# A change to a kernel

A Trainium2 kernel in raw Bass. Each change is traced through the code before it is run; then its result is given, and at the end why.

## The inputs

From the reference program:

~~~python
kernel_name = 'mk_conv_seq_d2_conv_nchw128_r4_f4dc82'
~~~

The reference program's inputs, by name, type and shape:

~~~text
x: float32 [32, 32, 16, 16]
L0_conv_ln1_w: float32 [32]
L0_conv_ln2_w: float32 [32]
L0_conv_dw_w: float32 [16, 1, 3, 3]
L0_conv_dw_b: float32 [16]
L0_conv_qkvl_w: float32 [32, 16, 1, 1]
L0_conv_qkvl_b: float32 [32]
L0_conv_fc1_w: float32 [128, 32, 1, 1]
L0_conv_fc1_b: float32 [128]
L0_conv_pos_w: float32 [128, 1, 3, 3]
L0_conv_pos_b: float32 [128]
L0_conv_fc2_w: float32 [32, 128, 1, 1]
L0_conv_fc2_b: float32 [32]
L1_conv_Wq: float32 [32, 32]
L1_conv_bq: float32 [32]
L1_conv_Wk: float32 [32, 32]
L1_conv_bk: float32 [32]
L1_conv_Wv: float32 [32, 32]
L1_conv_bv: float32 [32]
~~~

## The kernel

This version passes the check below. Parts that the changes do not touch are left out, as marked.

~~~python
from contextlib import ExitStack
import concourse.bass as bass
from concourse import mybir
ALU = mybir.AluOpType
ACT = mybir.ActivationFunctionType
F32 = mybir.dt.float32
AX_X = mybir.AxisListType.X
P = 128
C = 32
G = P // C
B = 32
SIDE = 16
NPIX = SIDE * SIDE
HALVES = 2
BH = B // G // HALVES
COLS = BH * NPIX
BANK = 512
NB = COLS // BANK
C2, C4 = C // 2, C // 4
HID = 128
ROW = SIDE + 1
PROWS = (SIDE + 2) * BH + 1
PADDED = PROWS * ROW
INNER = BH * ROW + 1
ROWS = SIDE * BH
TOK = COLS // P
PAIRS = BH // 2
CLASSES = 4
POOLED = NPIX // 4
BATCH_ORDER = [0, 2, 1, 3]
LN_EPS = 1e-5
TAPS = [(dy, dx) for dy in (-1, 0, 1) for dx in (-1, 0, 1)]
CENTRE = 4
ATTN_PE_TAPS = [4, 0, 1, 2]
ATTN_DVE_TAPS = [t for t in range(9) if t not in ATTN_PE_TAPS]
MLP_PE_TAPS = [0, 1, 2]
MLP_DVE_TAPS = [t for t in range(9) if t not in MLP_PE_TAPS]
def columns(sizes):
    at, out = 0, {}
    for name, n in sizes:
        out[name] = (at, at + n)
        at += n
    return out, at
FIRST_COLS, FIRST_N = columns([("centre", P), ("ident", P), ("mean", G), ("ln1_w", 1), ("ln2_w", 1)])
SECOND_COLS, SECOND_N = columns([
    ("attn_taps", P * len(ATTN_PE_TAPS)), ("attn_w", 9), ("attn_b", 1), ("qk_w", 2 * G * C4),
    ("qk_brow", 2 * G * C4), ("ones", P), ("pool", CLASSES * P), ("keep", P), ("is_v", 1),
])
THIRD_COLS, THIRD_N = columns([
# ... lines 50 to 53 left out
def build(nc, x_in, first_in, second_in, third_in, out):
    with ExitStack() as ctx:
        def sb(name, shape):
            return ctx.enter_context(nc.sbuf_tensor(name, shape, F32))
        def sem(name):
            return ctx.enter_context(nc.semaphore(name))
        ps = ctx.enter_context(nc.psum_tensor("ps", [P, 8, BANK], F32))
# ... lines 61 to 63 left out
        third = sb("third", [P, THIRD_N])
        padded = sb("padded", [P, HALVES * (1 + G), PADDED])
        acc = sb("acc", [P, HALVES * G, COLS])
        var_tok = sb("var_tok", [P, 2, HALVES, TOK * G])
        rstd_tok = sb("rstd_tok", [P, 2, HALVES, TOK * G])
        norm_parity = acc[:, 4:6, :].rearrange("p h (k n) -> p h k n", k=CLASSES)
        rstd_wide = acc[:, 6:8, :]
        eps_col = sb("eps_col", [P, 1])
        qk_tok = sb("qk_tok", [P, HALVES, PAIRS * CLASSES * 2 * G * C4])
        kf = sb("kf", [P, HALVES, PAIRS, P])
# ... lines 74 to 83 left out
        X = sb("X", [P, HALVES, COLS])
# ... lines 85 to 91 left out
        def c1(name):
            return first[:, FIRST_COLS[name][0]:FIRST_COLS[name][1]]
        def c2(name):
            return second[:, SECOND_COLS[name][0]:SECOND_COLS[name][1]]
        def c3(name):
            return third[:, THIRD_COLS[name][0]:THIRD_COLS[name][1]]
        def big(H, n=NB):
            return ps[:, 4 * H:4 * H + n, :]
        def small(H, which):
            return ps[:, 4 * H + NB + which, :]
        def tap_view(buf, tap, bank=None):
            dy, dx = TAPS[tap]
            off = INNER + dy * BH * ROW + dx
            n = ROWS if bank is None else ROWS // NB
            off += 0 if bank is None else bank * n * ROW
            return padded[:, buf, off:off + n * ROW].rearrange("p (r s) -> p r s", s=ROW)[:, :, 0:SIDE]
        def rows(ap):
            return ap.rearrange("p (r s) -> p r s", s=SIDE)
        def by_batch(ap):
            return ap.rearrange("p (y b s) -> p b y s", b=BH, s=SIDE)
        x_loaded = [sem(f"x_loaded{H}") for H in range(HALVES)]
        first_loaded, second_loaded, third_loaded = sem("first_loaded"), sem("second_loaded"), sem("third_loaded")
        dve_zeroed, pool_zeroed = sem("dve_zeroed"), sem("pool_zeroed")
        parity_split, skip_ready = sem("parity_split"), sem("skip_ready")
        centred, squared, var_ready = sem("centred"), sem("squared"), sem("var_ready")
        std_ready, rstd_ready, rstd_spread, normed = (
            sem("std_ready"), sem("rstd_ready"), sem("rstd_spread"), sem("normed"))
        attn_conv_pe, qk_proj, qk_gelu, k_pooled = (
            sem("attn_conv_pe"), sem("qk_proj"), sem("qk_gelu"), sem("k_pooled"))
        q_pooled, q_scaled, att_scores, att_exp_in, att_exp = (
            sem("q_pooled"), sem("q_scaled"), sem("att_scores"), sem("att_exp_in"), sem("att_exp"))
        att_placed, att_turned, mix_ready, attn_conv, attn_gelu, mixed, res1_ready = (
            sem("att_placed"), sem("att_turned"), sem("mix_ready"), sem("attn_conv"), sem("attn_gelu"),
            sem("mixed"), sem("res1_ready"))
        fc1_done, hid_gelu, conv_pe, conv_read, conv_done, conv_gelu, fc2_done, X_ready = (
            sem("fc1_done"), sem("hid_gelu"), sem("conv_pe"), sem("conv_read"), sem("conv_done"),
            sem("conv_gelu"), sem("fc2_done"), sem("X_ready"))
        q_proj, q_ready, k_proj, k_ready, v_proj, v_ready = (
            sem("q_proj"), sem("q_ready"), sem("k_proj"), sem("k_ready"), sem("v_proj"), sem("v_ready"))
        scores_done, max_ready, exp_done, v_scaled, av_done, y_ready, stored = (
            sem("scores_done"), sem("max_ready"), sem("exp_done"), sem("v_scaled"), sem("av_done"),
            sem("y_ready"), sem("stored"))
# ... lines 134 to 136 left out
        def _(sp):
            sp.dma_start(first[:, :], first_in).then_inc(first_loaded, 16)
            for H in range(HALVES):
                sp.dma_start(x[:, H, :], x_in[:, H * COLS:(H + 1) * COLS]).then_inc(x_loaded[H], 16)
            sp.dma_start(second[:, :], second_in).then_inc(second_loaded, 16)
            sp.dma_start(third[:, :], third_in).then_inc(third_loaded, 16)
            for beta in range(HALVES * BH):
                sp.wait_ge(y_ready, beta + 1)
                sp.dma_start(out[:, beta * NPIX:(beta + 1) * NPIX], y_out[:, beta, :]).then_inc(stored, 16)
            sp.wait_ge(stored, 16 * HALVES * BH)
        @block.gpsimd
        def _(pool):
            pool.memset(kf[:, :, :, :], 0.0).then_inc(pool_zeroed, 1)
            pool.memset(att_blocks[:, :, :, :], 0.0).then_inc(pool_zeroed, 1)
            pool.wait_ge(third_loaded, 16)
            for H in range(HALVES):
                pool.wait_ge(res1_ready, H + 1)
                pool.tensor_scalar(skip[:, H, :].rearrange("p (b y s) -> p b y s", b=BH, s=SIDE),
                                   by_batch(res1[:, H, :]), c3("fc2_b"), None, ALU.add).then_inc(skip_ready, 1)
        @block.tensor
        def _(pe):
            def centre(ln, H, src):
                for n in range(NB):
                    last = pe.matmul(big(H)[:, n, :], c1("centre"), src[:, H, n * BANK:(n + 1) * BANK],
                                     start=True, stop=True)
                last.then_inc(centred, 1)
            def variance(ln, H):
                pe.wait_ge(squared, HALVES * ln + H + 1)
                for t in range(TOK):
                    last = pe.matmul(small(H, 1)[:, t * G:(t + 1) * G], acc[:, 2 + H, t * P:(t + 1) * P],
                                     c1("mean"), start=True, stop=True)
                last.then_inc(var_ready, 1)
            def spread(ln, H):
                pe.wait_ge(rstd_ready, HALVES * ln + H + 1)
                for t in range(TOK):
                    last = pe.matmul(big(H)[:, t * P // BANK, t * P % BANK:t * P % BANK + P],
                                     rstd_wide[:, H, t * P:(t + 1) * P], c1("ident"),
                                     start=True, stop=True)
                last.then_inc(rstd_spread, 1)
            pe.wait_ge(first_loaded, 16)
            for H in range(HALVES):
                pe.wait_ge(x_loaded[H], 16)
                centre(0, H, x)
            for H in range(HALVES):
                variance(0, H)
            for H in range(HALVES):
                spread(0, H)
            pe.wait_ge(second_loaded, 16)
            pe.wait_ge(dve_zeroed, 4)
            for H in range(HALVES):
                pe.wait_ge(parity_split, H + 1)
# ... lines 188 to 196 left out
                last.then_inc(qk_proj, 1)
                pe.wait_ge(normed, H + 1)
                for n in range(NB):
                    for i, tap in enumerate(ATTN_PE_TAPS):
# ... lines 201 to 221 left out
            for H in range(HALVES):
                pe.wait_ge(att_placed, H + 1)
                for b in range(BH):
                    last = pe.transpose(small(H, 0)[:, b * P:(b + 1) * P], att_blocks[:, H, b, :], c1("ident"))
                last.then_inc(att_turned, 1)
            for H in range(HALVES):
                pe.wait_ge(mix_ready, H + 1)
                pe.wait_ge(attn_gelu, H + 1)
                for s, b in enumerate(BATCH_ORDER):
                    at = b * NPIX
                    last = pe.matmul(big(H)[:, at // BANK, at % BANK:at % BANK + NPIX], mix_w[:, H, s, :],
                                     by_batch(acc[:, H, :])[:, b, :, :], start=True, stop=True)
                last.then_inc(mixed, 1)
            for H in range(HALVES):
                pe.wait_ge(res1_ready, H + 1)
                centre(1, H, res1)
            for H in range(HALVES):
                variance(1, H)
            for H in range(HALVES):
                spread(1, H)
            pe.wait_ge(third_loaded, 16)
            TILES = HALVES * G
            def fc1(i):
                H, g = i // G, i % G
                pe.wait_ge(normed, HALVES + H + 1)
                if i >= 1:
                    pe.wait_ge(hid_gelu, i)
                lo = 64 * (g // 2)
                w = c3("fc1_w")[lo:lo + 64, (g % 2) * HID:(g % 2 + 1) * HID]
                for n in range(NB):
                    last = pe.matmul(ps[:, n, :], w, m[lo:lo + 64, H, n * BANK:(n + 1) * BANK],
                                     start=True, stop=True)
                last.then_inc(fc1_done, 1)
            def conv(i):
                pe.wait_ge(hid_gelu, i + 1)
                if i == 0:
                    pe.wait_ge(normed, 2 * HALVES)
                if i >= 2:
                    pe.wait_ge(conv_read, i - 1)
                for n in range(NB):
                    for j, tap in enumerate(MLP_PE_TAPS):
                        last = pe.matmul(ps[:, 2 + 2 * (i % 2) + n, :], c3("mlp_taps")[:, j * P:(j + 1) * P],
                                         tap_view(HALVES + i, tap, n), start=j == 0,
                                         stop=j == len(MLP_PE_TAPS) - 1)
                last.then_inc(conv_pe, 1)
# ... lines 267 to 290 left out
            fc2(1)
            def channel_proj(name, done, H, bank):
                for n in range(NB):
                    last = pe.matmul(ps[:, bank + n, :], c3(name), X[:, H, n * BANK:(n + 1) * BANK],
                                     start=True, stop=True)
                last.then_inc(done, 1)
            def value_proj(H, bank):
                for b in range(BH):
                    for jt in range(2):
                        at = (2 * b + jt) * P
                        last = pe.matmul(ps[:, bank + at // BANK, at % BANK:at % BANK + P],
                                         X[:, H, at:at + P], c3("wv"),
                                         start=True, stop=True)
                last.then_inc(v_proj, 1)
            def scores(n):
                H, b, gp = n // (2 * BH), n // 2 % BH, n % 2
                if n >= 2:
                    pe.wait_ge(exp_done, n - 1)
                for j in range(2):
                    lo = 64 * gp
                    for jt in range(2):
                        at = b * NPIX + jt * P
                        k = k_split[lo:lo + 64, j, H, at:at + P]
                        q = m[lo:lo + 64, H, b * NPIX:(b + 1) * NPIX]
                        last = pe.matmul(ps[:, 2 + 2 * (n % 2) + j, jt * NPIX:(jt + 1) * NPIX], k, q,
                                         start=True, stop=True)
                last.then_inc(scores_done, 1)
            def weighted_values(beta):
                pe.wait_ge(v_scaled, beta + 1)
                if beta >= 2:
                    pe.wait_ge(y_ready, beta - 1)
                for jt in range(2):
                    for g in range(G):
                        last = pe.matmul(ps[C * g:C * (g + 1), 6 + beta % 2, 0:NPIX], v_tok[:, beta, jt, g, :],
                                         prob[:, beta % 2, g, jt, :], start=jt == 0, stop=jt == 1)
                last.then_inc(av_done, 1)
            for H in range(HALVES):
                pe.wait_ge(X_ready, HALVES)
                if H:
                    pe.wait_ge(q_ready, 1)
                channel_proj("wq", q_proj, H, 0)
                if H == 0:
                    channel_proj("wk", k_proj, H, 2)
                    value_proj(H, 4)
                else:
                    pe.wait_ge(q_ready, 2)
                    channel_proj("wk", k_proj, H, 0)
                    pe.wait_ge(k_ready, 2)
                    value_proj(H, 0)
                pe.wait_ge(q_ready, H + 1)
                pe.wait_ge(k_ready, H + 1)
                pe.wait_ge(v_ready, H + 1)
                first_n = H * 2 * BH
                scores(first_n)
                scores(first_n + 1)
                for b in range(BH):
                    beta = H * BH + b
                    if b + 1 < BH:
                        scores(2 * beta + 2)
                        scores(2 * beta + 3)
                    weighted_values(beta)
        @block.scalar
        def _(act):
            def square(ln, H):
                act.wait_ge(centred, HALVES * ln + H + 1)
                act.activation(acc[:, 2 + H, :], big(H).rearrange("p n c -> p (n c)"),
                               ACT.Square).then_inc(squared, 1)
            def root(ln, H):
                act.wait_ge(var_ready, HALVES * ln + H + 1)
                act.activation(var_tok[:, ln, H, :], small(H, 1)[:, 0:TOK * G], ACT.Sqrt,
                               bias=eps_col[:, :]).then_inc(std_ready, 1)
            act.wait_ge(dve_zeroed, 4)
            for H in range(HALVES):
                square(0, H)
            for H in range(HALVES):
                root(0, H)
            for H in range(HALVES):
                act.wait_ge(normed, H + 1)
                whole = padded[:, H, INNER:INNER + ROWS * ROW].rearrange("p (y b s) -> p b y s", b=BH, s=ROW)
                for cl in range(CLASSES):
# ... lines 371 to 373 left out
                last.then_inc(parity_split, 1)
            act.wait_ge(second_loaded, 16)
            for H in range(HALVES):
                act.wait_ge(qk_proj, H + 1)
                act.activation(qk_tok[:, H, :], small(H, 0), ACT.Gelu).then_inc(qk_gelu, 1)
            for H in range(HALVES):
                act.wait_ge(q_pooled, H + 1)
                act.activation(qf[:, H, :, :].rearrange("p a d -> p (a d)"),
                               small(H, 1)[:, 64:64 + PAIRS * G * C4], ACT.Copy, scale=1.0 / 9.0
                               ).then_inc(q_scaled, 1)
            for H in range(HALVES):
                act.wait_ge(attn_conv, H + 1)
                act.activation(acc[:, H, :], acc[:, H, :], ACT.Gelu, bias=c2("attn_b")).then_inc(attn_gelu, 1)
            for H in range(HALVES):
                act.wait_ge(att_exp_in, H + 1)
                act.activation(att[:, H, :, :], att[:, H, :, :], ACT.Exp).then_inc(att_exp, 1)
            for H in range(HALVES):
                square(1, H)
            for H in range(HALVES):
                root(1, H)
            act.wait_ge(third_loaded, 16)
            TILES = HALVES * G
            def hidden(i):
                act.wait_ge(fc1_done, i + 1)
                act.activation(tap_view(HALVES + i, CENTRE), rows(ps[:, 0:NB, :].rearrange("p n c -> p (n c)")),
                               ACT.Gelu, bias=c3("fc1_b")).then_inc(hid_gelu, 1)
            def conv_act(i):
                act.wait_ge(conv_done, i + 1)
                act.activation(acc[:, i, :], acc[:, i, :], ACT.Gelu, bias=c3("pos_b")).then_inc(conv_gelu, 1)
            hidden(0)
            hidden(1)
# ... lines 405 to 409 left out
                conv_act(2 * pair + 1)
            def queries(H):
                act.wait_ge(q_proj, H + 1)
                act.activation(m[:, H, :], ps[:, 0:NB, :].rearrange("p n c -> p (n c)"), ACT.Identity,
                               bias=c3("bq")).then_inc(q_ready, 1)
            for H in range(HALVES):
                queries(H)
                for b in range(BH):
                    beta = H * BH + b
                    for gp in range(2):
                        n = 2 * beta + gp
                        act.wait_ge(max_ready, n + 1)
                        if gp == 0 and beta >= 2:
                            act.wait_ge(av_done, beta - 1)
                        for j in range(2):
                            for jt in range(2):
                                g = 2 * gp + j
                                last = act.activation(prob[:, beta % 2, g, jt, :],
                                                      ps[:, 2 + 2 * (n % 2) + j, jt * NPIX:(jt + 1) * NPIX],
                                                      ACT.Exp, scale=-1.0, bias=smin[:, n, 2 * j + jt:2 * j + jt + 1],
                                                      accum_out=psum_row[:, beta, jt, g:g + 1])
                        last.then_inc(exp_done, 1)
        @block.vector
        def _(dve):
            count = [0]
            def link(ins):
                count[0] += 1
                ins.then_inc(dve_chain, 1)
                dve.wait_ge(dve_chain, count[0])
            last_rows = (PROWS - 1 - BH) * ROW
            dve.memset(eps_col[:, :], LN_EPS).then_inc(dve_zeroed, 1)
            dve.memset(padded[:, :, 0:BH * ROW], 0.0).then_inc(dve_zeroed, 1)
            dve.memset(padded[:, :, last_rows:PADDED], 0.0).then_inc(dve_zeroed, 1)
            dve.memset(padded[:, :, BH * ROW:last_rows].rearrange("p n (r s) -> p n r s", s=ROW)[:, :, :, 0:1], 0.0
                       ).then_inc(dve_zeroed, 1)
            def invert(ln, H):
                dve.wait_ge(std_ready, HALVES * ln + H + 1)
                link(dve.reciprocal(rstd_tok[:, ln, H, :], var_tok[:, ln, H, :]))
                dve.tensor_copy(rstd_wide[:, H, :].rearrange("p (t c) -> p t c", c=C),
                                rstd_tok[:, ln, H, :].unsqueeze(2).to_broadcast([P, TOK * G, C])
                                ).then_inc(rstd_ready, 1)
            for H in range(HALVES):
                invert(0, H)
            for H in range(HALVES):
                dve.wait_ge(rstd_spread, H + 1)
                dve.scalar_tensor_tensor(out=tap_view(H, CENTRE), in0=rows(x[:, H, :]), scalar=c1("ln1_w"),
                                         in1=rows(big(H).rearrange("p n c -> p (n c)")), op0=ALU.mult,
                                         op1=ALU.mult).then_inc(normed, 1)
            dve.wait_ge(second_loaded, 16)
            dve.wait_ge(pool_zeroed, 1)
            def attn_taps(H):
                dve.wait_ge(attn_conv_pe, H + 1)
                dve.wait_ge(normed, H + 1)
                dve.wait_ge(dve_zeroed, 4)
                for j, tap in enumerate(ATTN_DVE_TAPS):
                    so_far = big(H).rearrange("p n c -> p (n c)") if j == 0 else acc[:, H, :]
                    ins = dve.scalar_tensor_tensor(out=rows(acc[:, H, :]), in0=tap_view(H, tap),
                                                   scalar=c2("attn_w")[:, tap:tap + 1], in1=rows(so_far),
                                                   op0=ALU.mult, op1=ALU.add)
                    if j < len(ATTN_DVE_TAPS) - 1:
                        link(ins)
                ins.then_inc(attn_conv, 1)
            def pool_keys(H):
                dve.wait_ge(qk_gelu, H + 1)
                k_cols = qk_tok[:, H, :].rearrange("p (a k w g d) -> p a w g d k", a=PAIRS, k=CLASSES, w=2, g=G)
                for pair in range(PAIRS):
                    ins = dve.tensor_reduce(
                        kf[:, H, pair, :].rearrange("p (g s) -> p g s", g=G)[:, :, C - C4:C],
                        k_cols[:, pair, 1, :, :, :], AX_X, ALU.max)
                ins.then_inc(k_pooled, 1)
            def softmax_in(H):
                dve.wait_ge(att_scores, H + 1)
                blocks = ps[:, 4 * H + NB:4 * H + NB + 2, 128:128 + PAIRS * G * C4].rearrange(
                    "p h (a g d) -> p h a g d", a=PAIRS, g=G)
                for g in range(G):
                    ins = dve.tensor_copy(
                        att[C * g:C * (g + 1), H, :, :].rearrange("p (h a) d -> p h a d", h=2),
                        blocks[C * g:C * (g + 1), :, :, g, :])
                link(ins)
                link(dve.tensor_reduce(att_max[:, H, :], att[:, H, :, :], AX_X, ALU.max))
                dve.tensor_tensor(att[:, H, :, :], att[:, H, :, :],
                                  att_max[:, H, :].unsqueeze(2).to_broadcast([P, BH, C4]), ALU.subtract
                                  ).then_inc(att_exp_in, 1)
            def softmax_out(H):
                dve.wait_ge(att_exp, H + 1)
                link(dve.tensor_reduce(att_sum[:, H, :], att[:, H, :, :], AX_X, ALU.add))
                link(dve.reciprocal(att_inv[:, H, :], att_sum[:, H, :]))
                link(dve.tensor_scalar(att_inv[:, H, :], att_inv[:, H, :], c2("is_v"), None, ALU.mult))
                for g in range(G):
                    sl = slice(C * g, C * (g + 1))
                    ins = dve.tensor_tensor(att_blocks[sl, H, :, C * (g + 1) - C4:C * (g + 1)], att[sl, H, :, :],
                                            att_inv[sl, H, :].unsqueeze(2).to_broadcast([C, BH, C4]), ALU.mult)
                ins.then_inc(att_placed, 1)
            for H in range(HALVES):
                pool_keys(H)
            attn_taps(0)
            for H in range(HALVES):
                softmax_in(H)
            attn_taps(1)
            dve.wait_ge(pool_zeroed, 2)
            for H in range(HALVES):
                softmax_out(H)
            for H in range(HALVES):
                dve.wait_ge(att_turned, H + 1)
                dve.tensor_tensor(mix_w[:, H, :, :], small(H, 0).rearrange("p (b c) -> p b c", b=BH),
                                  c2("keep").unsqueeze(1).to_broadcast([P, BH, P]), ALU.add
                                  ).then_inc(mix_ready, 1)
            for H in range(HALVES):
                dve.wait_ge(mixed, H + 1)
                dve.tensor_tensor(by_batch(res1[:, H, :]),
                                  big(H).rearrange("p n (b y s) -> p (n b) y s", y=SIDE, s=SIDE),
                                  by_batch(x[:, H, :]), ALU.add).then_inc(res1_ready, 1)
            for H in range(HALVES):
                invert(1, H)
            for H in range(HALVES):
                dve.wait_ge(rstd_spread, HALVES + H + 1)
                dve.wait_ge(res1_ready, H + 1)
                dve.scalar_tensor_tensor(out=m[:, H, :], in0=res1[:, H, :], scalar=c1("ln2_w"),
                                         in1=big(H).rearrange("p n c -> p (n c)"), op0=ALU.mult,
                                         op1=ALU.mult).then_inc(normed, 1)
            dve.wait_ge(third_loaded, 16)
            TILES = HALVES * G
            def finish_block(H):
                dve.wait_ge(fc2_done, H + 1)
                dve.wait_ge(skip_ready, H + 1)
                dve.tensor_tensor(X[:, H, :], ps[:, 6:8, :].rearrange("p n c -> p (n c)"), skip[:, H, :],
                                  ALU.add).then_inc(X_ready, 1)
            for pair in range(TILES // 2):
                if pair == 3:
                    finish_block(0)
                step = {}
                for j, tap in enumerate(MLP_DVE_TAPS):
                    for i in (2 * pair, 2 * pair + 1):
# ... lines 543 to 551 left out
                        if j == len(MLP_DVE_TAPS) - 1:
                            ins.then_inc(conv_done, 1)
                        elif j == 0:
                            ins.then_inc(conv_read, 1)
                            step[i] = conv_read, i + 1
                        else:
                            ins.then_inc(dve_chain, 1)
                            count[0] += 1
                            step[i] = dve_chain, count[0]
            finish_block(1)
            def keys_values(H):
                bank = 2 if H == 0 else 0
                dve.wait_ge(k_proj, H + 1)
                for par in range(2):
                    ins = dve.tensor_scalar(k_split[:, par, H, :], ps[:, bank:bank + NB, :].rearrange("p n c -> p (n c)"),
                                            c3("bk"), c3("minus_even" if par == 0 else "minus_odd"),
                                            ALU.add, ALU.mult)
                ins.then_inc(k_ready, 1)
                bank = 4 if H == 0 else 0
                dve.wait_ge(v_proj, H + 1)
                dve.tensor_tensor(v_tok[:, H * BH:(H + 1) * BH, :, :, :].rearrange("p b j g c -> p (b j) (g c)"),
                                  ps[:, bank:bank + NB, :].rearrange("p n (t c) -> p (n t) c", c=P),
                                  c3("bv").unsqueeze(1).to_broadcast([P, 2 * BH, P]), ALU.add).then_inc(v_ready, 1)
            def scale_values(beta):
                dve.wait_ge(exp_done, 2 * beta + 2)
                dve.wait_ge(v_ready, beta // BH + 1)
                link(dve.reciprocal(inv_row[:, beta, :, :], psum_row[:, beta, :, :]))
                v = v_tok[:, beta, :, :, :].rearrange("p j g c -> p (j g) c")
                dve.tensor_tensor(v, v, inv_row[:, beta, :, :].rearrange("p j g -> p (j g)").unsqueeze(2)
                                  .to_broadcast([P, 2 * G, C]), ALU.mult).then_inc(v_scaled, 1)
            def finish(beta):
                H, b = beta // BH, beta % BH
                dve.wait_ge(av_done, beta + 1)
                dve.tensor_tensor(y_out[:, beta, :], ps[:, 6 + beta % 2, 0:NPIX],
                                  X[:, H, b * NPIX:(b + 1) * NPIX], ALU.add).then_inc(y_ready, 1)
            for H in range(HALVES):
                keys_values(H)
                for b in range(BH):
                    beta = H * BH + b
                    for n in (2 * beta, 2 * beta + 1):
                        dve.wait_ge(scores_done, n + 1)
                        bank = 2 + 2 * (n % 2)
                        dve.tensor_reduce(smin[:, n, :], ps[:, bank:bank + 2, :].rearrange(
                            "p n (t i) -> p (n t) i", t=2), AX_X, ALU.min).then_inc(max_ready, 1)
                    if b >= 1:
                        scale_values(beta - 1)
                    if b >= 2:
                        finish(beta - 2)
                scale_values(H * BH + BH - 1)
                finish(H * BH + BH - 2)
                finish(H * BH + BH - 1)
def kernel(x, L0_conv_ln1_w, L0_conv_ln2_w, L0_conv_dw_w, L0_conv_dw_b, L0_conv_qkvl_w, L0_conv_qkvl_b,
           L0_conv_fc1_w, L0_conv_fc1_b, L0_conv_pos_w, L0_conv_pos_b, L0_conv_fc2_w, L0_conv_fc2_b,
           L1_conv_Wq, L1_conv_bq, L1_conv_Wk, L1_conv_bk, L1_conv_Wv, L1_conv_bv):
# ... lines 606 to 609 left out
    def arr(a):
        return np.asarray(a)
    def tiled(a):
        return np.tile(arr(a).reshape(-1, 1), (G, 1))
    def blocks(w):
        w = arr(w)
        out = np.zeros((P, P), f)
        for g in range(G):
            out[C * g:C * (g + 1), C * g:C * (g + 1)] = w
        return out
    def diagonal(v):
        out = np.zeros((len(v), len(v)), f)
        out[np.arange(len(v)), np.arange(len(v))] = v
        return out
    slot = np.arange(P) % C
    centre = blocks(np.eye(C, dtype=f) - f(1) / f(C))
    ident = np.eye(P, dtype=f)
    mean = np.zeros((P, G), f)
    for g in range(G):
        mean[C * g:C * (g + 1), g] = f(1) / f(C)
    side2 = SIDE // 2
    pool = np.zeros((P, CLASSES, P), f)
    for cl in range(CLASSES):
# ... lines 633 to 650 left out
    for tap in ATTN_PE_TAPS:
# ... lines 652 to 657 left out
    attn_w = np.zeros((C, 9), f)
    attn_w[:C2] = dw
    attn_b = np.concatenate([arr(L0_conv_dw_b), ball[3], ball[2]])
# ... lines 661 to 671 left out
    def side_by_side(cols, n, **parts):
        out = np.zeros((P, n), f)
        for name, (a, b) in cols.items():
            out[:, a:b] = parts[name].reshape(P, b - a)
        return out
    first = side_by_side(FIRST_COLS, FIRST_N, centre=centre, ident=ident, mean=mean,
                         ln1_w=tiled(L0_conv_ln1_w), ln2_w=tiled(L0_conv_ln2_w))
    second = side_by_side(SECOND_COLS, SECOND_N, attn_taps=np.concatenate(taps, 1), attn_w=np.tile(attn_w, (G, 1)),
                          attn_b=tiled(attn_b), qk_w=qk_w, qk_brow=qk_brow, ones=ones, pool=pool, keep=keep,
                          is_v=is_v)
    third = side_by_side(THIRD_COLS, THIRD_N, fc1_w=fc1_w, fc1_b=arr(L0_conv_fc1_b),
# ... lines 683 to 686 left out
                         bv=np.broadcast_to(np.tile(arr(L1_conv_bv), G), (P, P)),
# ... lines 688 to 691 left out
    args = [nc.dram_tensor(n, a.shape, F32, kind="ExternalInput").ap() for n, a in arrays.items()]
    args.append(nc.dram_tensor("y", (P, HALVES * COLS), F32, kind="ExternalOutput").ap())
# ... lines 694 to 698 left out
~~~

## The check

Each version is built for the chip and then run in the instruction-level simulator with its race detector on. The run must end, and the outputs must be finite and agree with the reference within bounds. A version can fail by a data race, a semaphore race, a deadlock, NaN or inf, wrong values, a read of memory that it has not written, or a refusal by the build. The simulator fills memory that was never written with NaN and refuses most reads of bytes that still belong to an earlier tile.

## Change 1, to the kernel above

~~~diff
--- before.py
+++ after.py
@@ -23,10 +23,11 @@
 PADDED = PROWS * ROW
 INNER = BH * ROW + 1
 ROWS = SIDE * BH
-TOK = COLS // P
 PAIRS = BH // 2
 CLASSES = 4
 POOLED = NPIX // 4
+GROUPS = HALVES * BH * 2
+DEEP = 3
 BATCH_ORDER = [0, 2, 1, 3]
 LN_EPS = 1e-5
 TAPS = [(dy, dx) for dy in (-1, 0, 1) for dx in (-1, 0, 1)]
@@ -41,7 +42,7 @@
         out[name] = (at, at + n)
         at += n
     return out, at
-FIRST_COLS, FIRST_N = columns([("centre", P), ("ident", P), ("mean", G), ("ln1_w", 1), ("ln2_w", 1)])
+FIRST_COLS, FIRST_N = columns([("centre", P), ("ident", P), ("mean", P), ("ln1_w", 1), ("ln2_w", 1)])
 SECOND_COLS, SECOND_N = columns([
     ("attn_taps", P * len(ATTN_PE_TAPS)), ("attn_w", 9), ("attn_b", 1), ("qk_w", 2 * G * C4),
     ("qk_brow", 2 * G * C4), ("ones", P), ("pool", CLASSES * P), ("keep", P), ("is_v", 1),
@@ -64,10 +65,8 @@
         third = sb("third", [P, THIRD_N])
         padded = sb("padded", [P, HALVES * (1 + G), PADDED])
         acc = sb("acc", [P, HALVES * G, COLS])
-        var_tok = sb("var_tok", [P, 2, HALVES, TOK * G])
-        rstd_tok = sb("rstd_tok", [P, 2, HALVES, TOK * G])
         norm_parity = acc[:, 4:6, :].rearrange("p h (k n) -> p h k n", k=CLASSES)
-        rstd_wide = acc[:, 6:8, :]
+        rstd = acc[:, 6:8, :]
         eps_col = sb("eps_col", [P, 1])
         qk_tok = sb("qk_tok", [P, HALVES, PAIRS * CLASSES * 2 * G * C4])
         kf = sb("kf", [P, HALVES, PAIRS, P])
@@ -114,14 +113,13 @@
         dve_zeroed, pool_zeroed = sem("dve_zeroed"), sem("pool_zeroed")
         parity_split, skip_ready = sem("parity_split"), sem("skip_ready")
         centred, squared, var_ready = sem("centred"), sem("squared"), sem("var_ready")
-        std_ready, rstd_ready, rstd_spread, normed = (
-            sem("std_ready"), sem("rstd_ready"), sem("rstd_spread"), sem("normed"))
+        log_ready, rstd_ready, normed = sem("log_ready"), sem("rstd_ready"), sem("normed")
         attn_conv_pe, qk_proj, qk_gelu, k_pooled = (
             sem("attn_conv_pe"), sem("qk_proj"), sem("qk_gelu"), sem("k_pooled"))
         q_pooled, q_scaled, att_scores, att_exp_in, att_exp = (
             sem("q_pooled"), sem("q_scaled"), sem("att_scores"), sem("att_exp_in"), sem("att_exp"))
-        att_placed, att_turned, mix_ready, attn_conv, attn_gelu, mixed, res1_ready = (
-            sem("att_placed"), sem("att_turned"), sem("mix_ready"), sem("attn_conv"), sem("attn_gelu"),
+        att_placed, att_turned, mix_ready, attn_sum, attn_gelu, mixed, res1_ready = (
+            sem("att_placed"), sem("att_turned"), sem("mix_ready"), sem("attn_sum"), sem("attn_gelu"),
             sem("mixed"), sem("res1_ready"))
         fc1_done, hid_gelu, conv_pe, conv_read, conv_done, conv_gelu, fc2_done, X_ready = (
             sem("fc1_done"), sem("hid_gelu"), sem("conv_pe"), sem("conv_read"), sem("conv_done"),
@@ -162,25 +160,16 @@
                 last.then_inc(centred, 1)
             def variance(ln, H):
                 pe.wait_ge(squared, HALVES * ln + H + 1)
-                for t in range(TOK):
-                    last = pe.matmul(small(H, 1)[:, t * G:(t + 1) * G], acc[:, 2 + H, t * P:(t + 1) * P],
-                                     c1("mean"), start=True, stop=True)
+                for n in range(NB):
+                    last = pe.matmul(big(H)[:, n, :], c1("mean"), acc[:, 2 + H, n * BANK:(n + 1) * BANK],
+                                     start=True, stop=True)
                 last.then_inc(var_ready, 1)
-            def spread(ln, H):
-                pe.wait_ge(rstd_ready, HALVES * ln + H + 1)
-                for t in range(TOK):
-                    last = pe.matmul(big(H)[:, t * P // BANK, t * P % BANK:t * P % BANK + P],
-                                     rstd_wide[:, H, t * P:(t + 1) * P], c1("ident"),
-                                     start=True, stop=True)
-                last.then_inc(rstd_spread, 1)
             pe.wait_ge(first_loaded, 16)
             for H in range(HALVES):
                 pe.wait_ge(x_loaded[H], 16)
                 centre(0, H, x)
             for H in range(HALVES):
                 variance(0, H)
-            for H in range(HALVES):
-                spread(0, H)
             pe.wait_ge(second_loaded, 16)
             pe.wait_ge(dve_zeroed, 4)
             for H in range(HALVES):
@@ -237,8 +226,6 @@
                 centre(1, H, res1)
             for H in range(HALVES):
                 variance(1, H)
-            for H in range(HALVES):
-                spread(1, H)
             pe.wait_ge(third_loaded, 16)
             TILES = HALVES * G
             def fc1(i):
@@ -304,15 +291,15 @@
                 last.then_inc(v_proj, 1)
             def scores(n):
                 H, b, gp = n // (2 * BH), n // 2 % BH, n % 2
-                if n >= 2:
-                    pe.wait_ge(exp_done, n - 1)
+                if n >= DEEP:
+                    pe.wait_ge(exp_done, n - DEEP + 1)
                 for j in range(2):
                     lo = 64 * gp
                     for jt in range(2):
                         at = b * NPIX + jt * P
                         k = k_split[lo:lo + 64, j, H, at:at + P]
                         q = m[lo:lo + 64, H, b * NPIX:(b + 1) * NPIX]
-                        last = pe.matmul(ps[:, 2 + 2 * (n % 2) + j, jt * NPIX:(jt + 1) * NPIX], k, q,
+                        last = pe.matmul(ps[:, 2 * (n % DEEP) + j, jt * NPIX:(jt + 1) * NPIX], k, q,
                                          start=True, stop=True)
                 last.then_inc(scores_done, 1)
             def weighted_values(beta):
@@ -324,46 +311,43 @@
                         last = pe.matmul(ps[C * g:C * (g + 1), 6 + beta % 2, 0:NPIX], v_tok[:, beta, jt, g, :],
                                          prob[:, beta % 2, g, jt, :], start=jt == 0, stop=jt == 1)
                 last.then_inc(av_done, 1)
-            for H in range(HALVES):
-                pe.wait_ge(X_ready, HALVES)
-                if H:
-                    pe.wait_ge(q_ready, 1)
-                channel_proj("wq", q_proj, H, 0)
-                if H == 0:
-                    channel_proj("wk", k_proj, H, 2)
-                    value_proj(H, 4)
-                else:
-                    pe.wait_ge(q_ready, 2)
-                    channel_proj("wk", k_proj, H, 0)
-                    pe.wait_ge(k_ready, 2)
-                    value_proj(H, 0)
-                pe.wait_ge(q_ready, H + 1)
-                pe.wait_ge(k_ready, H + 1)
-                pe.wait_ge(v_ready, H + 1)
-                first_n = H * 2 * BH
-                scores(first_n)
-                scores(first_n + 1)
-                for b in range(BH):
-                    beta = H * BH + b
-                    if b + 1 < BH:
-                        scores(2 * beta + 2)
-                        scores(2 * beta + 3)
-                    weighted_values(beta)
+            pe.wait_ge(X_ready, HALVES)
+            channel_proj("wq", q_proj, 0, 0)
+            channel_proj("wk", k_proj, 0, 2)
+            channel_proj("wq", q_proj, 1, 6)
+            pe.wait_ge(q_ready, 1)
+            channel_proj("wk", k_proj, 1, 0)
+            value_proj(0, 4)
+            pe.wait_ge(k_ready, 1)
+            value_proj(1, 2)
+            pe.wait_ge(q_ready, 2)
+            pe.wait_ge(k_ready, 2)
+            pe.wait_ge(v_ready, 2)
+            for n in range(DEEP):
+                scores(n)
+            for beta in range(HALVES * BH):
+                if 2 * beta + DEEP < GROUPS:
+                    scores(2 * beta + DEEP)
+                weighted_values(beta)
+                if 2 * beta + DEEP + 1 < GROUPS:
+                    scores(2 * beta + DEEP + 1)
         @block.scalar
         def _(act):
             def square(ln, H):
                 act.wait_ge(centred, HALVES * ln + H + 1)
                 act.activation(acc[:, 2 + H, :], big(H).rearrange("p n c -> p (n c)"),
                                ACT.Square).then_inc(squared, 1)
-            def root(ln, H):
+            def inverse_root(ln, H):
                 act.wait_ge(var_ready, HALVES * ln + H + 1)
-                act.activation(var_tok[:, ln, H, :], small(H, 1)[:, 0:TOK * G], ACT.Sqrt,
-                               bias=eps_col[:, :]).then_inc(std_ready, 1)
+                act.activation(rstd[:, H, :], big(H).rearrange("p n c -> p (n c)"), ACT.Ln,
+                               bias=eps_col[:, :]).then_inc(log_ready, 1)
+                act.wait_ge(log_ready, HALVES * ln + H + 1)
+                act.activation(rstd[:, H, :], rstd[:, H, :], ACT.Exp, scale=-0.5).then_inc(rstd_ready, 1)
             act.wait_ge(dve_zeroed, 4)
             for H in range(HALVES):
                 square(0, H)
             for H in range(HALVES):
-                root(0, H)
+                inverse_root(0, H)
             for H in range(HALVES):
                 act.wait_ge(normed, H + 1)
                 whole = padded[:, H, INNER:INNER + ROWS * ROW].rearrange("p (y b s) -> p b y s", b=BH, s=ROW)
@@ -382,15 +366,15 @@
                                small(H, 1)[:, 64:64 + PAIRS * G * C4], ACT.Copy, scale=1.0 / 9.0
                                ).then_inc(q_scaled, 1)
             for H in range(HALVES):
-                act.wait_ge(attn_conv, H + 1)
-                act.activation(acc[:, H, :], acc[:, H, :], ACT.Gelu, bias=c2("attn_b")).then_inc(attn_gelu, 1)
-            for H in range(HALVES):
                 act.wait_ge(att_exp_in, H + 1)
                 act.activation(att[:, H, :, :], att[:, H, :, :], ACT.Exp).then_inc(att_exp, 1)
             for H in range(HALVES):
+                act.wait_ge(attn_sum, len(ATTN_DVE_TAPS) * (H + 1))
+                act.activation(acc[:, H, :], acc[:, H, :], ACT.Gelu, bias=c2("attn_b")).then_inc(attn_gelu, 1)
+            for H in range(HALVES):
                 square(1, H)
             for H in range(HALVES):
-                root(1, H)
+                inverse_root(1, H)
             act.wait_ge(third_loaded, 16)
             TILES = HALVES * G
             def hidden(i):
@@ -410,10 +394,11 @@
                 conv_act(2 * pair + 1)
             def queries(H):
                 act.wait_ge(q_proj, H + 1)
-                act.activation(m[:, H, :], ps[:, 0:NB, :].rearrange("p n c -> p (n c)"), ACT.Identity,
+                act.activation(m[:, H, :], ps[:, 6 * H:6 * H + NB, :].rearrange("p n c -> p (n c)"), ACT.Identity,
                                bias=c3("bq")).then_inc(q_ready, 1)
-            for H in range(HALVES):
-                queries(H)
+            queries(0)
+            queries(1)
+            for H in range(HALVES):
                 for b in range(BH):
                     beta = H * BH + b
                     for gp in range(2):
@@ -425,7 +410,7 @@
                             for jt in range(2):
                                 g = 2 * gp + j
                                 last = act.activation(prob[:, beta % 2, g, jt, :],
-                                                      ps[:, 2 + 2 * (n % 2) + j, jt * NPIX:(jt + 1) * NPIX],
+                                                      ps[:, 2 * (n % DEEP) + j, jt * NPIX:(jt + 1) * NPIX],
                                                       ACT.Exp, scale=-1.0, bias=smin[:, n, 2 * j + jt:2 * j + jt + 1],
                                                       accum_out=psum_row[:, beta, jt, g:g + 1])
                         last.then_inc(exp_done, 1)
@@ -442,33 +427,26 @@
             dve.memset(padded[:, :, last_rows:PADDED], 0.0).then_inc(dve_zeroed, 1)
             dve.memset(padded[:, :, BH * ROW:last_rows].rearrange("p n (r s) -> p n r s", s=ROW)[:, :, :, 0:1], 0.0
                        ).then_inc(dve_zeroed, 1)
-            def invert(ln, H):
-                dve.wait_ge(std_ready, HALVES * ln + H + 1)
-                link(dve.reciprocal(rstd_tok[:, ln, H, :], var_tok[:, ln, H, :]))
-                dve.tensor_copy(rstd_wide[:, H, :].rearrange("p (t c) -> p t c", c=C),
-                                rstd_tok[:, ln, H, :].unsqueeze(2).to_broadcast([P, TOK * G, C])
-                                ).then_inc(rstd_ready, 1)
-            for H in range(HALVES):
-                invert(0, H)
-            for H in range(HALVES):
-                dve.wait_ge(rstd_spread, H + 1)
+            for H in range(HALVES):
+                dve.wait_ge(rstd_ready, H + 1)
                 dve.scalar_tensor_tensor(out=tap_view(H, CENTRE), in0=rows(x[:, H, :]), scalar=c1("ln1_w"),
-                                         in1=rows(big(H).rearrange("p n c -> p (n c)")), op0=ALU.mult,
-                                         op1=ALU.mult).then_inc(normed, 1)
+                                         in1=rows(rstd[:, H, :]), op0=ALU.mult, op1=ALU.mult
+                                         ).then_inc(normed, 1)
             dve.wait_ge(second_loaded, 16)
             dve.wait_ge(pool_zeroed, 1)
-            def attn_taps(H):
-                dve.wait_ge(attn_conv_pe, H + 1)
-                dve.wait_ge(normed, H + 1)
-                dve.wait_ge(dve_zeroed, 4)
-                for j, tap in enumerate(ATTN_DVE_TAPS):
-                    so_far = big(H).rearrange("p n c -> p (n c)") if j == 0 else acc[:, H, :]
-                    ins = dve.scalar_tensor_tensor(out=rows(acc[:, H, :]), in0=tap_view(H, tap),
-                                                   scalar=c2("attn_w")[:, tap:tap + 1], in1=rows(so_far),
-                                                   op0=ALU.mult, op1=ALU.add)
-                    if j < len(ATTN_DVE_TAPS) - 1:
-                        link(ins)
-                ins.then_inc(attn_conv, 1)
+            def attn_tap(H, j):
+                if j == 0:
+                    dve.wait_ge(attn_conv_pe, H + 1)
+                    dve.wait_ge(normed, H + 1)
+                    dve.wait_ge(dve_zeroed, 4)
+                    so_far = big(H).rearrange("p n c -> p (n c)")
+                else:
+                    dve.wait_ge(attn_sum, len(ATTN_DVE_TAPS) * H + j)
+                    so_far = acc[:, H, :]
+                tap = ATTN_DVE_TAPS[j]
+                dve.scalar_tensor_tensor(out=rows(acc[:, H, :]), in0=tap_view(H, tap),
+                                         scalar=c2("attn_w")[:, tap:tap + 1], in1=rows(so_far),
+                                         op0=ALU.mult, op1=ALU.add).then_inc(attn_sum, 1)
             def pool_keys(H):
                 dve.wait_ge(qk_gelu, H + 1)
                 k_cols = qk_tok[:, H, :].rearrange("p (a k w g d) -> p a w g d k", a=PAIRS, k=CLASSES, w=2, g=G)
@@ -500,15 +478,22 @@
                     ins = dve.tensor_tensor(att_blocks[sl, H, :, C * (g + 1) - C4:C * (g + 1)], att[sl, H, :, :],
                                             att_inv[sl, H, :].unsqueeze(2).to_broadcast([C, BH, C4]), ALU.mult)
                 ins.then_inc(att_placed, 1)
-            for H in range(HALVES):
-                pool_keys(H)
-            attn_taps(0)
-            for H in range(HALVES):
-                softmax_in(H)
-            attn_taps(1)
+            n_taps = len(ATTN_DVE_TAPS)
+            pool_keys(0)
+            pool_keys(1)
+            attn_tap(0, 0)
+            attn_tap(0, 1)
+            softmax_in(0)
+            for j in range(2, n_taps):
+                attn_tap(0, j)
+            softmax_in(1)
+            attn_tap(1, 0)
             dve.wait_ge(pool_zeroed, 2)
-            for H in range(HALVES):
-                softmax_out(H)
+            softmax_out(0)
+            attn_tap(1, 1)
+            softmax_out(1)
+            for j in range(2, n_taps):
+                attn_tap(1, j)
             for H in range(HALVES):
                 dve.wait_ge(att_turned, H + 1)
                 dve.tensor_tensor(mix_w[:, H, :, :], small(H, 0).rearrange("p (b c) -> p b c", b=BH),
@@ -520,13 +505,11 @@
                                   big(H).rearrange("p n (b y s) -> p (n b) y s", y=SIDE, s=SIDE),
                                   by_batch(x[:, H, :]), ALU.add).then_inc(res1_ready, 1)
             for H in range(HALVES):
-                invert(1, H)
-            for H in range(HALVES):
-                dve.wait_ge(rstd_spread, HALVES + H + 1)
+                dve.wait_ge(rstd_ready, HALVES + H + 1)
                 dve.wait_ge(res1_ready, H + 1)
                 dve.scalar_tensor_tensor(out=m[:, H, :], in0=res1[:, H, :], scalar=c1("ln2_w"),
-                                         in1=big(H).rearrange("p n c -> p (n c)"), op0=ALU.mult,
-                                         op1=ALU.mult).then_inc(normed, 1)
+                                         in1=rstd[:, H, :], op0=ALU.mult, op1=ALU.mult
+                                         ).then_inc(normed, 1)
             dve.wait_ge(third_loaded, 16)
             TILES = HALVES * G
             def finish_block(H):
@@ -559,7 +542,7 @@
                             count[0] += 1
                             step[i] = dve_chain, count[0]
             finish_block(1)
-            def keys_values(H):
+            def keys(H):
                 bank = 2 if H == 0 else 0
                 dve.wait_ge(k_proj, H + 1)
                 for par in range(2):
@@ -567,7 +550,8 @@
                                             c3("bk"), c3("minus_even" if par == 0 else "minus_odd"),
                                             ALU.add, ALU.mult)
                 ins.then_inc(k_ready, 1)
-                bank = 4 if H == 0 else 0
+            def values(H):
+                bank = 4 if H == 0 else 2
                 dve.wait_ge(v_proj, H + 1)
                 dve.tensor_tensor(v_tok[:, H * BH:(H + 1) * BH, :, :, :].rearrange("p b j g c -> p (b j) (g c)"),
                                   ps[:, bank:bank + NB, :].rearrange("p n (t c) -> p (n t) c", c=P),
@@ -585,21 +569,25 @@
                 dve.tensor_tensor(y_out[:, beta, :], ps[:, 6 + beta % 2, 0:NPIX],
                                   X[:, H, b * NPIX:(b + 1) * NPIX], ALU.add).then_inc(y_ready, 1)
             for H in range(HALVES):
-                keys_values(H)
+                keys(H)
+            for H in range(HALVES):
+                values(H)
+            for H in range(HALVES):
                 for b in range(BH):
                     beta = H * BH + b
                     for n in (2 * beta, 2 * beta + 1):
                         dve.wait_ge(scores_done, n + 1)
-                        bank = 2 + 2 * (n % 2)
+                        bank = 2 * (n % DEEP)
                         dve.tensor_reduce(smin[:, n, :], ps[:, bank:bank + 2, :].rearrange(
                             "p n (t i) -> p (n t) i", t=2), AX_X, ALU.min).then_inc(max_ready, 1)
-                    if b >= 1:
+                    if beta >= 1:
                         scale_values(beta - 1)
-                    if b >= 2:
+                    if beta >= 2:
                         finish(beta - 2)
-                scale_values(H * BH + BH - 1)
-                finish(H * BH + BH - 2)
-                finish(H * BH + BH - 1)
+            last_beta = HALVES * BH - 1
+            scale_values(last_beta)
+            finish(last_beta - 1)
+            finish(last_beta)
 def kernel(x, L0_conv_ln1_w, L0_conv_ln2_w, L0_conv_dw_w, L0_conv_dw_b, L0_conv_qkvl_w, L0_conv_qkvl_b,
            L0_conv_fc1_w, L0_conv_fc1_b, L0_conv_pos_w, L0_conv_pos_b, L0_conv_fc2_w, L0_conv_fc2_b,
            L1_conv_Wq, L1_conv_bq, L1_conv_Wk, L1_conv_bk, L1_conv_Wv, L1_conv_bv):
@@ -624,9 +612,7 @@
     slot = np.arange(P) % C
     centre = blocks(np.eye(C, dtype=f) - f(1) / f(C))
     ident = np.eye(P, dtype=f)
-    mean = np.zeros((P, G), f)
-    for g in range(G):
-        mean[C * g:C * (g + 1), g] = f(1) / f(C)
+    mean = blocks(np.full((C, C), f(1) / f(C)))
     side2 = SIDE // 2
     pool = np.zeros((P, CLASSES, P), f)
     for cl in range(CLASSES):
~~~

### Trace

1. Hunks in order.
- Constants: `TOK` removed; `GROUPS` = 2·4·2 = 16 and `DEEP` = 3 added.
- `mean` becomes [P, P], so `FIRST_N` grows to 386.
- `var_tok` and `rstd_tok` removed; `acc[:, 6:8, :]` is renamed `rstd`.
- Semaphores: `std_ready` and `rstd_spread` go, `log_ready` is new, `attn_conv` becomes `attn_sum`.
- PE: `variance` writes `big(H)`; `spread` removed. `scores` rotates through three bank pairs; the projection prologue is flattened.
- ACT: `inverse_root` is Ln then Exp; the attention Exp moves ahead of the attention Gelu; both `queries` come first, from banks 0,1 and 6,7.
- DVE: `invert` removed; taps interleave with the softmax; `keys` and `values` split; one run of eight betas.
- Host: `mean` is a block matrix.

2. Shapes. BH = 4, COLS = 1024, NB = 2, PAIRS = 2. `blocks(np.full((C, C), 1/C))` is [128,128] and symmetric, so `c1("mean")` as stationary gives every channel the mean square of its own group. Output per n is [128,512], one bank. The `first` tile grows by 124·4 = 496 bytes per partition; the two removed tiles free 2·512 bytes. Space shrinks.

3. Does `variance` overwrite `big(H)` while ACT still squares it? `square` reads `big(H)` and increments `squared`; PE does `pe.wait_ge(squared, HALVES * ln + H + 1)`. For (0,0) that is 1, for (0,1) 2, for (1,0) 3, for (1,1) 4. ACT increments in the same order. The write follows the read.

4. `inverse_root`: waits `var_ready` at 2·ln+H+1, Ln(var + eps) goes into `rstd[:, H, :]`, then `act.wait_ge(log_ready, ...)` with 1, 2, 3, 4 covers the same-engine read after write before the in-place Exp with scale −0.5. The result is (var+eps)^−0.5. `eps_col` is written by DVE and covered by `act.wait_ge(dve_zeroed, 4)`. Mean squares are nonnegative and eps is positive, so Ln takes positive inputs. The PSUM source and SBUF destination are legal for ScalarE.

5. Removed waits in LN1. DVE formerly waited `rstd_spread`; now `rstd_ready` ≥ H+1. That reaches `var_ready`, `squared`, `centred`, then `x_loaded[H]` and `first_loaded`, so `x` and `ln1_w` are ordered. PE's next writer of `big(H)` is the attention convolution, behind `pe.wait_ge(normed, H + 1)`; `normed` follows Exp, which follows Ln's read of `big(H)`. `parity_split` also follows `normed`.

6. Is `rstd` overwritten too soon? `norm_parity` uses acc 4 and 5, not 6 and 7. LN2's Ln writes acc 6 and 7; ACT earlier waited `normed` ≥ 1 and ≥ 2, so LN1 readers are done. Its last readers are the DVE ops producing `normed` 3 and 4. MLP tiles 6 and 7 write acc later, after `conv(0)` has waited `normed` ≥ 4 and convolution output has gone back to DVE. acc 2+H is rewritten by `square(1,H)` after ACT waited `var_ready` 1 and 2.

7. LN2 PSUM. `centre(1,H)` waits `res1_ready`, whose producer read `big(H)`. After the variances, `fc1(0)` writes banks 0,1 only after `normed` ≥ 3, which implies Ln(1,0) has read them. `conv(1)` writes banks 4,5 after the `normed` ≥ 4 wait at `conv(0)`. Closed.

8. Attention taps. `ATTN_DVE_TAPS` = [3,5,6,7,8], five. For H=0: tap 0 increments to 1, tap 1 waits 1, tap 2 waits 2 across `softmax_in(0)`, tap 4 waits 4 and brings 5. For H=1: tap 0 brings 6, tap 1 waits 5+1 = 6, tap 4 waits 9, ending at 10. ACT waits 5 and 10. Could another engine's increment satisfy one? Only DVE increments `attn_sum`, and its queue is strict FIFO. Every in-place `acc[:, H, :]` update waits for its predecessor's exact count.

9. Does the new order cycle? DVE: keys, taps(0,0..1), `softmax_in(0)`, taps(0,2..4), `softmax_in(1)`, tap(1,0), `softmax_out(0)`. ACT: after `q_scaled`, Exp(0) on `att_exp_in` 1, Exp(1) on 2, then Gelu on 5 and 10. `softmax_out(0)` needs Exp(0), whose input is already issued. `softmax_out(1)` needs Exp(1), likewise. Keeping Gelu first in ACT would have mattered for tap(1,·), but Exp now precedes it. Transposes need `att_placed` only. `mixed` waits `attn_gelu`, so `big(H)` is no longer being read by tap 0. PE lines 201 to 221, which produce the scores, are left out.

10. `dve_chain`: taps no longer call `link`, so `count` is lower, but it still increases exactly with each chain increment, and MLP steps store `count[0]`. Consistent in the printed lines; 543 to 551 are left out.

11. Projection prologue. `X_ready` ≥ 2 implies banks 2–5 were read by taps and 6,7 by `finish_block`. wq0 goes to 0,1; wk0 to 2,3; wq1 to 6,7. wk1 into 0,1 follows `q_ready` ≥ 1. Values 0 go to 4,5. Values 1 into 2,3 follow `k_ready` ≥ 1, incremented on the second `keys(0)` op. Readers: `queries(1)` takes `6 * H` = 6; `keys(1)` bank 0; `values(0)` 4; `values(1)` 2. All match. DVE order k0, k1, v0, v1 needs `k_proj` 1, 2, then `v_proj` 1, 2; PE's stop for `k_ready` 1 is met before k1. No cycle.

12. Score banks. Before `scores(0)` PE has waited `q_ready`, `k_ready`, `v_ready` all at 2, so all eight banks are read out. n=0,1,2 use pairs 0, 2, 4; n=3 waits `exp_done` ≥ 1 and reuses 0; n=8 waits 6 and reuses 4 from n=5; n=15 waits 13 and reuses 0 from n=12. ACT's exp n itself followed DVE's `max_ready` n+1, so both readers are covered. DVE and ACT use `2 * (n % DEEP)` too. Banks 6,7 stay with weighted values.

13. PE order: s0 s1 s2, s3 w0 s4, s5 w1 s6, ..., s15 w6, w7. w0 needs `v_scaled` 1, which DVE gives after reducing n=2,3; s3 precedes w0. s4 waits `exp_done` 2. Middle, w3: needs DVE past n=8,9; s9 is issued before w3 with `exp_done` 7, and exp 6 needs `av_done` 2, already issued as w1. w3 needs `y_ready` 2, from `finish(1)` in DVE's beta 3, after `av_done` 2. Last: DVE reduces 14, 15, scales 6, finishes 5; w7 needs `y_ready` 6, met; then scale 7, finish 6, 7. Each score from 3 to 15 is issued once. Stores see `y_ready` up to 8.

14. Buffers under depth three. `prob[:, beta % 2]` is guarded by `av_done` ≥ beta−1. `smin` and `psum_row` are indexed by n and beta. `m[:, 1, :]` is written earlier, but after `q_proj` 2, beyond all `fc1` reads. `v_tok` scaling waits `v_ready` and `exp_done` 2·beta+2. Storage for `k_split`, `prob` and `y_out` is in left-out lines; possible aliases there cannot be read.

15. Weighing: no printed access is left unordered and no count misses. The riskiest new access is `scores(2)` into banks 4,5 and `scores(0..1)` into 0–3, closed by `pe.wait_ge(k_ready, 2)` and `pe.wait_ge(v_ready, 2)`. The remaining risk is in unseen aliases and uses of removed names. The forecast is a pass.

Verdict before the run: it passes the check (chance of passing: 88 in 100).

### Result

The version passed the check.

## Why change 1 passed

A near version deadlocked:

~~~text
DeadlockException: Deadlock detected!
simulate(): machine quiescent with 47 timeline(s) still parked — deadlock:
  core 0 I-162: parked on SemWait { wait: SyncWait { sync_type: semaphore, id: 124, ant_name: Some("att_placed"), wait_mode: sem_ge_imm, wait_value: Some(1), wait_reg: None }, receive_overhead_ns: 29 }
[cut]
~~~

From that version to this one:

~~~diff
--- before.py
+++ after.py
@@ -367,9 +367,9 @@
                                ).then_inc(q_scaled, 1)
             for H in range(HALVES):
+                act.wait_ge(att_exp_in, H + 1)
+                act.activation(att[:, H, :, :], att[:, H, :, :], ACT.Exp).then_inc(att_exp, 1)
+            for H in range(HALVES):
                 act.wait_ge(attn_sum, len(ATTN_DVE_TAPS) * (H + 1))
                 act.activation(acc[:, H, :], acc[:, H, :], ACT.Gelu, bias=c2("attn_b")).then_inc(attn_gelu, 1)
-            for H in range(HALVES):
-                act.wait_ge(att_exp_in, H + 1)
-                act.activation(att[:, H, :, :], att[:, H, :, :], ACT.Exp).then_inc(att_exp, 1)
             for H in range(HALVES):
                 square(1, H)
~~~

The easiest place to break was the crossing of the DVE and ACT queues in attention. DVE issues `attn_tap(1, 0)`, then `softmax_out(0)`, which does `dve.wait_ge(att_exp, H + 1)`. Taps 1 to 4 of half 1 come only after that. With five DVE taps per half, `attn_sum` stands at 6 there. ACT's half-1 Gelu waits for 10.

In the passing version ACT runs both Exps, gated only by `att_exp_in`, before either Gelu. Both `softmax_in` calls precede the stall point on DVE, so `att_exp` reaches 2 without any further tap.

In the near version Gelu came first. ACT stops at `attn_sum` 10; the increments 7 to 10 sit behind DVE's wait for `att_exp` 1, whose Exp sits behind that Gelu. The message names one parked wait, `att_placed` at 1. That is PE's transpose wait, a consequence: `att_placed` reaches 1 only at the end of `softmax_out(0)`. The ACT and DVE pair is not in the printed message, but the single moved loop pins it.

The deciding rule is from the code together with the Trainium skill's PSUM page: ScalarE and VectorE queues are strict FIFO, so an instruction behind an unmet wait cannot run. The same cycle would therefore stall a chip; not run.

The trace in hindsight. The forecast was right. Step 9 decided it: it walks both queues, notes that `softmax_out(0)` needs only Exp(0), and says Gelu first "would have mattered for tap(1,·)". It does not write out the cycle at `attn_sum` 6 against 10. Step 15 names the score banks as the riskiest access, while the near version broke at the ACT order. Steps 9, 10 and 14 flag left-out lines; step 6 also leans on unprinted MLP lines for acc 6 and 7. The pass settles, for the simulator, the doubts about aliases and leftover uses of removed names.

To carry over. When one engine's work is interleaved between two chains that another in-order engine also serves, list both queues and check, at each wait, that the increments it needs are not queued behind a wait of the other engine whose own increment is queued behind this one.
